# A change to a kernel

A Trainium2 kernel in raw Bass for eight cores. Each change is traced through the code before it is run; then its result is given, and at the end why.

## The inputs

From the reference program:

~~~python
kernel_name = 'mk_vit_tower_d2_tok_img1024_r4_b74220'
~~~

The reference program's inputs, by name, type and shape, before any split over the cores:

~~~text
x: float32 [16, 3, 96, 96]
L0_tok_W1: float32 [768, 256]
L0_tok_b1: float32 [256]
L0_tok_W2: float32 [256, 256]
L0_tok_b2: float32 [256]
L0_attn_qkv_w: float32 [256, 768]
L0_attn_qkv_b: float32 [768]
L0_attn_out_w: float32 [256, 256]
L0_attn_out_b: float32 [256]
L0_attn_w1: float32 [256, 1024]
L0_attn_b1: float32 [1024]
L0_attn_w2: float32 [1024, 256]
L0_attn_b2: float32 [256]
L0_attn_g1: float32 [256]
L0_attn_be1: float32 [256]
L0_attn_g2: float32 [256]
L0_attn_be2: float32 [256]
L0_ffn_shared_up: float32 [2, 128, 256]
L0_ffn_shared_down: float32 [2, 256, 128]
L0_ffn_routed_up: float32 [16, 128, 256]
L0_ffn_routed_down: float32 [16, 256, 128]
L0_ffn_router_w: float32 [16, 256]
L1_attn_Wq: float32 [256, 256]
L1_attn_bq: float32 [256]
L1_attn_Wk: float32 [256, 256]
L1_attn_bk: float32 [256]
L1_attn_Wv: float32 [256, 256]
L1_attn_bv: float32 [256]
L1_attn_Wo: float32 [256, 256]
L1_attn_bo: float32 [256]
L1_ffn_in_proj_w: float32 [4, 768, 256]
L1_ffn_in_proj_b: float32 [4, 768]
L1_ffn_out_proj_w: float32 [4, 256, 256]
L1_ffn_out_proj_b: float32 [4, 256]
L1_ffn_ln1_w: float32 [4, 256]
L1_ffn_ln1_b: float32 [4, 256]
L1_ffn_lin1_w: float32 [4, 1024, 256]
L1_ffn_lin1_b: float32 [4, 1024]
L1_ffn_lin2_w: float32 [4, 256, 1024]
L1_ffn_lin2_b: float32 [4, 256]
L1_ffn_ln2_w: float32 [4, 256]
L1_ffn_ln2_b: float32 [4, 256]
L1_ffn_gate_w: float32 [4, 256]
L1_ffn_gate_b: float32 [4]
~~~

## The kernel

This version passes the check below. Parts that the changes do not touch are left out, as marked.

~~~python
from contextlib import ExitStack
import numpy as np
import concourse.bass as bass
from concourse import mybir
F32 = mybir.dt.float32
ALU = mybir.AluOpType
ACT = mybir.ActivationFunctionType
AX = mybir.AxisListType
P = 128
CORES = 8
IMAGES = 16
IMG = IMAGES // CORES
TOK = 36
T = IMG * TOK
D = 256
C = D // P
HEADS = 16
HD = D // HEADS
PATCH = 768
KP = PATCH // P
# ... lines 21 to 24 left out
BANK = 512
SHARED, ROUTED, TOPK = 2, 16, 4
MOE = SHARED + ROUTED
EXPERTS, TOP2 = 4, 2
LN_EPS = 1e-5
# ... lines 30 to 35 stand in the diff
STACK = max(STACKS)
# ... lines 37 to 43 stand in the diff
def bias_columns():
    names = [("tok_b1", C), ("g1", C), ("be1", C), ("g2", C), ("be2", C), ("l0_b1", FB)]
    for e in range(EXPERTS):
        names += [(f"e{e}_bq", C), (f"e{e}_bk", C), (f"e{e}_bv", C), (f"e{e}_b1", FB),
                  (f"e{e}_g1", C), (f"e{e}_be1", C)]
    at, out = 0, {}
    for name, n in names:
# ... lines 51 to 57 stand in the diff
    for name, n in ROWS.items():
        out[name] = slice(at, at + n)
        at += n
    return out, at
def weight_pieces():
    pieces = [(f"tok_w1{k}", KP // W1_PARTS * D) for k in range(W1_PARTS)]
    pieces += [("tok_w2", C * D), ("l0_qkv", C * 3 * D), ("l0_out", C * D),
# ... lines 65 to 71 stand in the diff
    for name, n in pieces:
        source[name] = slice(at, at + n)
        at += n
    last = f"e{EXPERTS - 1}_qkv"
    held = source[last].start
    for name, n in pieces:
        s = source[name]
# ... lines 79 to 103 stand in the diff
    k[:, K_IDENT:K_IDENT + P] = np.eye(P)
    k[:, K_BLOCK:K_BLOCK + P] = p[:, None] // HD == p[None] // HD
    k[:, K_BLOCK + P:K_HALF] = p[:, None] // HD == np.arange(HC)[None]
    k[:, K_HALF:K_STACK] = p[:, None] // HD % HB == np.arange(HB)[None]
# ... lines 108 to 128 stand in the diff
    source, place, weight_columns, held = weight_pieces()
    with ExitStack() as ctx:
        def sb(name, shape):
            return ctx.enter_context(nc.sbuf_tensor(name, shape, F32))
        def sem(name):
            return ctx.enter_context(nc.semaphore(name))
        a_bank = [ctx.enter_context(nc.psum_tensor(f"a_bank{i}", [P, BANK], F32)) for i in range(3)]
        s_bank = ctx.enter_context(nc.psum_tensor("s_bank", [P, 2, BANK], F32))
        a_bank += [s_bank[:, 0], s_bank[:, 1]]
        f_bank = [ctx.enter_context(nc.psum_tensor(f"f_bank{i}", [P, BANK], F32)) for i in range(3)]
        w = sb("w", [P, held])
        kc = sb("kc", [P, K_SHAPE])
        bias = sb("bias", [P, nbias])
        row = sb("row", [P, nrows])
        first_row = sb("first_row", [P, P])
        zeros = sb("zeros", [P, P])
# ... lines 145 to 156 left out
        xt = sb("xt", [P, C, T])
# ... lines 158 to 162 left out
        def part(partitions, *shape):
            at = taken[0]
            taken[0] = at + int(np.prod(shape))
            assert taken[0] <= HEADS ** 3
            names = "abcd"[:len(shape)]
            return scratch[0:partitions, at:taken[0]].rearrange(
                f"p ({' '.join(names)}) -> p {' '.join(names)}", **dict(zip(names[1:], shape[1:])))
        xp = part(P, KP, T)
        qk_e = part(T, 2 * D)
        qk_pos = part(T, 2 * D)
        vx = part(T, C, IMG, P + HC)
        kv = part(P, C, IMG, P + HC)
        y = part(PADDED, D)
        act_t = scratch[:, 0:MOE * T].rearrange("p (e t) -> p e t", t=T)
        probs = sb("probs", [T, ROUTED])
        gates = sb("gates", [T, ROUTED])
        pick = sb("pick", [T, 4, ROUTED])
# ... lines 180 to 197 stand in the diff
        v_stack = part(STACK * TOK, IMG, D)
        ex = part(PADDED, HEADS, TOK)
        pt = part(STACK * TOK, len(STACKS), PADDED)
# ... lines 201 to 209 left out
        def early_part(*shape):
            nonlocal early
            at, early = early, early + int(np.prod(shape))
# ... lines 213 to 216 left out
        def late_part(*shape, partitions=T):
            nonlocal late
            at, late = late, late + int(np.prod(shape))
            assert late <= late_end
            names = "abc"[:len(shape)]
            return w[0:partitions, at:late].rearrange(
                f"p ({' '.join(names)}) -> p {' '.join(names)}", **dict(zip(names[1:], shape[1:])))
# ... lines 224 to 226 left out
        x1_b = [late_part(D) for _ in range(2)]
        kx.append(late_part(C, HB, T, partitions=P))
        attn_sum = late_part(D)
# ... lines 230 to 237 stand in the diff
        on = sb("on", [PADDED, D])
        ot = sb("ot", [P, C, T])
        x1 = sb("x1", [P, C, T])
        acc = sb("acc", [T, D])
        w_dma = {name: sem(f"{name}_dma") for name in source}
        patch_dma, ident_dma, shape_dma, bias_dma, row_dma, gates_dma = (
            sem(n) for n in ("patch_dma", "ident_dma", "shape_dma", "bias_dma", "row_dma", "gates_dma"))
        zeros_set, row_zero = sem("zeros_set"), sem("row_zero")
        first_row_zero, first_row_set = sem("first_row_zero"), sem("first_row_set")
        norm_centred, norm_ready, norm_ready_act = sem("norm_centred"), sem("norm_ready"), sem("norm_ready_act")
        norm_t_full, norm_t_ready = sem("norm_t_full"), sem("norm_t_ready")
        sum_full = sem("sum_full")
        up_full, hid_ready = sem("up_full"), sem("hid_ready")
        var_ready, rstd_ready = sem("var_ready"), sem("rstd_ready")
        residual_ready = sem("residual_ready")
        half_set, dve_step = sem("half_set"), sem("dve_step")
        tok_full, tok_ready = sem("tok_full"), sem("tok_ready")
        ones_set = sem("ones_set")
        qk_full, v_full = sem("qk_full"), sem("v_full")
        elu_exp, elu_ready = sem("elu_exp"), sem("elu_ready")
        vx_ready, q_t_full, q_t_ready = sem("vx_ready"), sem("q_t_full"), sem("q_t_ready")
        kv_full, kv_ready, y_full, y_ready = sem("kv_full"), sem("kv_ready"), sem("y_full"), sem("y_ready")
        y_t_full, y_t_ready = sem("y_t_full"), sem("y_t_ready")
# ... lines 261 to 272 stand in the diff
        means_ready, logits_full, gate_in, gate_exp, gate_ready = (
            sem(n) for n in ("means_ready", "logits_full", "gate_in", "gate_exp", "gate_ready"))
        gate_t_full, gate_t_ready, base_full, base_ready = (
            sem(n) for n in ("gate_t_full", "gate_t_ready", "base_full", "base_ready"))
        ek_full, eq_full, ev_full, ev_ready = (sem(n) for n in ("ek_full", "eq_full", "ev_full", "ev_ready"))
        ev_copied, ev_dma = sem("ev_copied"), sem("ev_dma")
        q_ready, k_ready = sem("q_ready"), sem("k_ready")
        first_v_full = sem("first_v_full")
        scores_full, scores_in, exp_ready, p_t_full, p_t_ready = (
            sem(n) for n in ("scores_full", "scores_in", "exp_ready", "p_t_full", "p_t_ready"))
        o_full, o_ready, o_t_full, o_t_ready = (sem(n) for n in ("o_full", "o_ready", "o_t_full", "o_t_ready"))
        attn_full, z1_ready, z1_t_full, x1_ready, x1_b_ready = (
            sem(n) for n in ("attn_full", "z1_ready", "z1_t_full", "x1_ready", "x1_b_ready"))
        eup_full, relu_ready = sem("eup_full"), sem("relu_ready")
        gain2_gated, ffn_full, ffn_taken, ffn_centred, acc_ready, out_dma = (
            sem(n) for n in ("gain2_gated", "ffn_full", "ffn_taken", "ffn_centred", "acc_ready", "out_dma"))
        block = ctx.enter_context(nc.Block())
        def weight(name, k, n, cols):
            at = place[name].start + k * n
            return w[:, at + cols.start:at + cols.stop]
        def bc(name, c):
            at = bcol[name][0] + c
            return bias[:, at:at + 1]
        def ident(r, n):
            return kc[r.start:r.stop, K_IDENT + r.start:K_IDENT + r.start + n]
# ... lines 298 to 308 left out
        def routed_place(r):
            if r < ROUTED - 2:
                return [a_bank[0], a_bank[4], a_bank[1], a_bank[3]][r // 2 % 4][0:T, D * (r % 2):D * (r % 2 + 1)]
            return [a_bank[3], f_bank[0]][r - (ROUTED - 2)][0:T, 0:D]
# ... lines 313 to 315 left out
        class Tally:
            def __init__(self, eng):
                self.eng, self.n = eng, {}
# ... lines 319 to 329 stand in the diff
        rstd_of_ffn = [first_root + n for n in (2, 4, 6, 7)]
        @block.sync
        def _(sp):
            def load(name):
# ... lines 334 to 344 left out
            sp.dma_start(kc[:, K_IDENT:K_BLOCK], constants[:, K_IDENT:K_BLOCK]).then_inc(ident_dma, 16)
            for _ in range(2):
                load(next(names))
            sp.dma_start(kc[:, K_BLOCK:], constants[:, K_BLOCK:]).then_inc(shape_dma, 16)
# ... lines 349 to 368 left out
        def _(pool):
            t = Tally(pool)
            def root(n=0):
                t.more(var_ready)
                nc.gpsimd.tensor_tensor(rstd[:, n:n + 1], var_eps[:, n:n + 1], minus_half[:], ALU.pow
                                        ).then_inc(rstd_ready, 1)
            nc.gpsimd.memset(row[:], 0.0).then_inc(row_zero, 1)
            nc.gpsimd.memset(first_row[:], 0.0).then_inc(first_row_zero, 1)
            pool.wait_ge(first_row_zero, 1)
# ... lines 378 to 383 stand in the diff
            root(1)
            pool.wait_ge(shape_dma, 16)
            for i in range(IMG):
                for c in range(C):
                    nc.gpsimd.tensor_copy(vx[:, c, i, P:], kc[tokens, K_IMAGE + i:K_IMAGE + i + 1]
# ... lines 389 to 403 stand in the diff
            pool.wait_ge(norm_ready, 5)
            pool.wait_ge(norm_ready_act, 5)
            for e in range(EXPERTS):
                nc.gpsimd.tensor_tensor(x_ob[:, e], z[:], out_b[:, e], ALU.add).then_inc(x_ob_ready, 1)
            def residual1(e):
                pool.wait_ge(z1_ready, e + 1)
                nc.gpsimd.tensor_tensor(x1_b[e % 2], z[:], gain1[:, e], ALU.mult).then_inc(x1_gained, 1)
                pool.wait_ge(x1_gained, e + 1)
                pool.wait_ge(bias1_ready, 1)
                nc.gpsimd.tensor_tensor(x1_b[e % 2], x1_b[e % 2], bias1[:, e], ALU.add).then_inc(x1_b_ready, 1)
# ... lines 414 to 431 left out
        def _(pe):
            t = Tally(pe)
            def wait_weight(name):
                pe.wait_ge(w_dma[name], 16)
            def project(o, lhs, name, n, cols, kn=C, start=True, stop=True):
                for k in range(kn):
                    last = nc.tensor.matmul(o, lhs[:, k], weight(name, k, n, cols),
                                            start=start and k == 0, stop=stop and k == kn - 1)
                return last
# ... lines 441 to 444 left out
            def stay_warm(o, wait):
                for _ in range(WARM[wait]):
                    nc.tensor.matmul(o[:, 0:P], zeros[:], zeros[:], start=True, stop=True)
            def add_bias(o, name, cols=slice(None)):
                return nc.tensor.matmul(o, first_row[:, 0:o.shape[0]], row[:, rowat[name]][:, cols], start=True, stop=False)
# ... lines 450 to 561 left out
            def moe_up(e, then=None):
                g, j = divmod(e, PER_BANK)
                _, n = UP_GROUPS[g]
# ... lines 565 to 575 left out
            def moe_down(e, c):
# ... lines 577 to 596 left out
                elif r >= 0 and (r % 2 or r == ROUTED - 2):
# ... lines 598 to 601 left out
            for e in range(MOE):
                if e + ahead < MOE:
                    moe_up(e + ahead, e)
                else:
# ... lines 606 to 685 stand in the diff
            t.more(norm_t_ready, C)
            def project_k(e, c):
                wait_weight(f"e{e}_qkv")
# ... lines 689 to 692 left out
                for k in range(C):
                    last = nc.tensor.matmul(k_place(e)[:, T * c:T * (c + 1)],
                                            weight(f"e{e}_qkv", k, 3 * D, slice(D + P * c, D + P * (c + 1))), xt[:, k],
# ... lines 696 to 719 left out
            def project_v(e):
# ... lines 721 to 725 left out
                project(v_place(e), xt, f"e{e}_qkv", 3 * D, slice(2 * D, 3 * D)).then_inc(ev_full, 1)
            def scores(e):
# ... lines 728 to 903 left out
        def _(act_e):
# ... lines 905 to 910 left out
            act_e.dma_start(row[0:1], rows.unsqueeze(0)).then_inc(row_dma, 16)
            def features(o, c):
                return o[:, T * c:T * (c + 1)]
            def scale_chunk():
                t.more(norm_centred)
                act_e.wait_ge(rstd_ready, rstd_of_norm[t.n[norm_centred.name] - 1])
                a.activation(z[:, P:], centred[:, P:], ACT.Identity, scale=rstd[:, 0:1]).then_inc(norm_ready_act, 1)
            def norm_taken(g=None, b=None):
                scale_chunk()
                t.more(norm_t_full)
                if g:
                    a.activation(xt[:, 0], features(a_bank[1], 0), ACT.Identity, scale=bc(g, 0), bias=bc(b, 0)
                                 ).then_inc(norm_t_ready, 1)
                else:
                    a.activation(xt[:, 0], features(a_bank[1], 0), ACT.Copy).then_inc(norm_t_ready, 1)
                t.more(norm_t_full)
            act_e.wait_ge(bias_dma, 16)
            for c in range(C):
                act_e.wait_ge(tok_full, c + 1)
                a.activation(xt[:, c], [a_bank[1], a_bank[0]][c][:, 0:T], ACT.Silu, bias=bc("tok_b1", c)).then_inc(tok_ready, 1)
            norm_taken("g1", "be1")
            nc.scalar.preload_act_table_set("exp_and_others")
            for n, j in enumerate((1, 0)):
                f, bank = slice(D * j, D * (j + 1)), [a_bank[0], f_bank[1]][j][0:T, 0:D]
                act_e.wait_ge(qk_full, n + 1)
                a.activation(qk_e[:, f], bank, ACT.Exp).then_inc(elu_exp, 1)
                a.activation(qk_pos[:, f], bank, ACT.Relu).then_inc(elu_exp, 1)
            act_e.wait_ge(q_t_full, 1)
            a.activation(xt[:].rearrange("p c t -> p (c t)"), a_bank[1][:, 0:C * T], ACT.Copy).then_inc(q_t_ready, 1)
            act_e.wait_ge(y_t_full, 1)
            y_t = a_bank[1][:, 0:C * PADDED].rearrange("p (c r) -> p c r", c=C)
            for i in range(IMG):
                a.activation(xt[:, :, toks_of[i]], y_t[:, :, rows_of[i]], ACT.Copy).then_inc(y_t_ready, 1)
            norm_taken("g2", "be2")
            nc.scalar.preload_act_table_set("gelu_and_others")
            for j in range(FB):
                act_e.wait_ge(up_full, j + 1)
                a.activation(hid[:, j], ffn_bank[j % len(ffn_bank)][:, 0:T], ACT.Gelu, bias=bc("l0_b1", j)).then_inc(hid_ready, 1)
            nc.scalar.preload_act_table_set("exp_and_others")
            norm_taken()
            act_e.wait_ge(router_in, 1)
            a.activation(probs[:], a_bank[3][0:T, 0:ROUTED], ACT.Exp, bias=lim[:, 0:1]).then_inc(router_exp, 1)
            for g in range(MOE // 2):
                act_e.wait_ge(moe_up_full, g + 1)
                a.activation(act_t[:, 2 * g:2 * g + 2].rearrange("p e t -> p (e t)"), f_bank[g % 3][:, 0:2 * T], ACT.Gelu
# ... lines 956 to 979 stand in the diff
                if e == 0:
                    act_e.wait_ge(pads_zero, 2)
                for c in range(C):
                    a.activation(qt[:, e, c, 0:T], features(q_place(e), c), ACT.Identity, bias=bc(f"e{e}_bq", c)
                                 ).then_inc(q_ready, 1)
            def exponentials(e):
                act_e.wait_ge(scores_in, e + 1)
                a.activation(ex[:], ex[:], ACT.Exp, scale=HD ** -0.5).then_inc(exp_ready, 1)
            def probs_t(e):
                act_e.wait_ge(p_t_full, 2 * e + 1)
                a.activation(pt[:, 0:4].rearrange("p g q -> p (g q)"), a_bank[0][0:STACK * TOK, 0:4 * PADDED], ACT.Copy
                             ).then_inc(p_t_ready, 1)
                act_e.wait_ge(p_t_full, 2 * e + 2)
# ... lines 993 to 995 left out
            def outputs_t(e):
                act_e.wait_ge(o_t_full, e + 1)
                for c in range(C):
                    o_t = a_bank[1][:, PADDED * c:PADDED * c + ROW * IMG].rearrange("p (i r) -> p i r", r=ROW)[:, :, 0:TOK]
                    a.activation(ot[:, c].rearrange("p (i t) -> p i t", t=TOK), o_t, ACT.Identity,
                                 bias=bc(f"e{e}_bv", c)).then_inc(o_t_ready, 1)
            def affine1(e):
                act_e.wait_ge(z1_t_full, e + 1)
                for c in range(C):
                    a.activation(x1[:, c], features(a_bank[0], c), ACT.Identity, scale=bc(f"e{e}_g1", c),
                                 bias=bc(f"e{e}_be1", c)).then_inc(x1_ready, 1)
            def copy_v(e):
                act_e.wait_ge(ev_full, e)
                if e > 2:
                    act_e.wait_ge(ev_dma, 16 * IMG * STACK * (e - 2))
                a.activation(v_tok[e % 2], v_place(e), ACT.Copy).then_inc(ev_copied, 1)
            def relu(e, j):
                act_e.wait_ge(eup_full, FB * e + j + 1)
                a.activation(hid[:, j], up_place(j), ACT.Relu, bias=bc(f"e{e}_b1", j)).then_inc(relu_ready, 1)
# ... lines 1015 to 1020 left out
            act_e.wait_ge(gate_in, 1)
            a.activation(gw[:], gw[:], ACT.Exp).then_inc(gate_exp, 1)
# ... lines 1023 to 1053 left out
        def _(dve):
# ... lines 1055 to 1057 left out
            def step(ins):
                done[0] += 1
                ins.then_inc(dve_step, 1)
                dve.wait_ge(dve_step, done[0])
# ... lines 1062 to 1125 left out
            v.tensor_tensor(y.rearrange("p (c s d) -> p c s d", c=C, d=HD),
                            o[:, :, 0:P].rearrange("p c (s d) -> p c s d", d=HD),
                            d2.unsqueeze(3).to_broadcast([PADDED, C, HC, HD]), ALU.mult).then_inc(y_ready, 1)
# ... lines 1129 to 1131 left out
            v.tensor_tensor(h[:], h[:], total, ALU.add).then_inc(residual_ready, 1)
# ... lines 1133 to 1136 left out
            v.tensor_copy(h[:], total).then_inc(residual_ready, 1)
            norm_taken()
            dve.wait_ge(router_full, 1)
            v.tensor_reduce(lim[:], a_bank[3][0:T, 0:ROUTED], AX.X, ALU.max, negate=True).then_inc(router_in, 1)
# ... lines 1141 to 1149 left out
            for r in range(ROUTED):
                if r < ROUTED - 1:
                    dve.wait_ge(routed_full, min(r // 2 + 1, ROUTED // 2 - 1) + (r == ROUTED - 2))
                else:
                    t.more(sum_full)
                if r:
                    dve.wait_ge(routed_summed, r)
                v.scalar_tensor_tensor(h[:], routed_place(r), gates[:, r:r + 1], h[:], ALU.mult, ALU.add
                                       ).then_inc(residual_ready if r == ROUTED - 1 else routed_summed, 1)
            dve.wait_ge(residual_ready, 4)
# ... lines 1160 to 1224 stand in the diff
            v.tensor_copy(h[:], total).then_inc(residual_ready, 1)
            norm_taken()
            dve.wait_ge(norm_t_ready, C * 5)
            tr = xt[:].rearrange("p c (i t) -> p (c i) t", t=TOK)
            v.tensor_copy(xt3[:], tr.unsqueeze(2).to_broadcast([P, C * IMG, STACK, TOK])).then_inc(stacked, 1)
            step(v.tensor_reduce(xm[:].rearrange("p c i -> p (c i)"), tr, AX.X, ALU.add))
            v.tensor_scalar(xm_t[:].rearrange("p c i t -> p (c i) t"),
                            xm[:].rearrange("p c i -> p (c i)").unsqueeze(2).to_broadcast([P, C * IMG, TOK]),
                            1.0 / TOK, None, ALU.mult).then_inc(means_ready, 1)
            def values(e):
# ... lines 1235 to 1245 left out
            def keys(e):
                dve.wait_ge(ek_full, e + 1)
                for c in range(C):
                    v.scalar_tensor_tensor(kx[e][:, c], k_place(e)[:, T * c:T * (c + 1)].unsqueeze(1).to_broadcast([P, HB, T]),
                                           bc(f"e{e}_bk", c), kc[:, K_HALF:K_STACK].unsqueeze(2).to_broadcast([P, HB, T]),
                                           ALU.add, ALU.mult).then_inc(k_ready, 1)
            def shift_scores(e):
                dve.wait_ge(scores_full, 2 * (e + 1))
                s4 = s_bank[0:PADDED, :, 0:C * HB * TOK].rearrange("p b (n k) -> p b n k", k=TOK)
# ... lines 1255 to 1263 left out
            def normalise_out(e):
                dve.wait_ge(o_full, e + 1)
                for r in rows_of:
                    v.tensor_tensor(on[r].rearrange("p (n d) -> p n d", d=HD),
                                    a_bank[2][r, 0:D].rearrange("p (n d) -> p n d", d=HD),
                                    ex_sum[r].unsqueeze(2).to_broadcast([TOK, HEADS, HD]), ALU.mult).then_inc(o_ready, 1)
# ... lines 1270 to 1311 left out
            v.tensor_scalar(gw[:], lg[:, 0:EXPERTS], top[:, 0:1], None, ALU.subtract).then_inc(gate_in, 1)
# ... lines 1313 to 1318 left out
            for e in range(EXPERTS):
# ... lines 1320 to 1324 left out
                else:
# ... lines 1326 to 1330 left out
                    v.scalar_tensor_tensor(gw[:], gw[:], lim[:, 0:1], keep, ALU.mult, ALU.mult).then_inc(gate_ready, 1)
# ... lines 1332 to 1338 left out
                if e == 0:
                    dve.wait_ge(base_full, 1)
                    v.tensor_tensor(acc[:], a_bank[2][0:T, 0:D], h[:], ALU.add).then_inc(base_ready, 1)
                if n + 1 < EXPERTS:
                    values(n + 1)
                    sums(n + 1)
                if e == 0:
                    keys(3)
            ffn_norm(EXPERTS - 1)
            accumulate(EXPERTS - 1)
# ... lines 1349 to 1354 stand in the diff
    import concourse.bacc as bacc
    from concourse.bass_utils import run_bass_kernel_spmd
    a = {k: np.asarray(v) for k, v in inputs.items()}
    patches = a["x"].reshape(CORES, IMG, 3, 6, 16, 6, 16).transpose(0, 2, 4, 6, 1, 3, 5).reshape(CORES, KP, P, T)
    patches = patches.transpose(0, 2, 1, 3)
    order = head_columns(softmax_order())
    ups = np.concatenate([a["L0_ffn_shared_up"], a["L0_ffn_routed_up"]])
    downs = np.concatenate([a["L0_ffn_shared_down"], a["L0_ffn_routed_down"]])
    w = {f"tok_w1{k}": part for k, part in enumerate(np.split(a["L0_tok_W1"], W1_PARTS))}
    w |= {"tok_w2": a["L0_tok_W2"], "l0_qkv": a["L0_attn_qkv_w"], "l0_out": a["L0_attn_out_w"],
          "l0_up": a["L0_attn_w1"], "l0_down": a["L0_attn_w2"]}
    for g, (e, n) in enumerate(UP_GROUPS):
        w[f"moe_up{g}"] = ups[e:e + n].reshape(n * P, D).T
# ... lines 1368 to 1374 stand in the diff
        f = {n: a[f"L1_ffn_{n}"][e] for n in ("in_proj_w", "in_proj_b", "out_proj_w", "out_proj_b", "lin1_w", "lin1_b",
                                              "lin2_w", "lin2_b", "ln1_w", "ln1_b")}
        iw, ib = f["in_proj_w"].T, f["in_proj_b"]
        w[f"e{e}_qkv"] = np.concatenate([iw[:, 0:2 * D], iw[:, 2 * D:][:, order]], axis=1)
        w[f"e{e}_out"] = f["out_proj_w"].T[order]
        w[f"e{e}_up"], w[f"e{e}_down"] = f["lin1_w"].T, f["lin2_w"].T
        vectors |= {f"e{e}_bq": ib[0:D], f"e{e}_bk": ib[D:2 * D], f"e{e}_bv": ib[2 * D:][order],
                    f"e{e}_b1": f["lin1_b"], f"e{e}_g1": f["ln1_w"], f"e{e}_be1": f["ln1_b"]}
    source, _, _, _ = weight_pieces()
# ... lines 1384 to 1390 stand in the diff
        "biases": np.concatenate([vectors[n].reshape(k, P).T for n, (_, k) in bcol.items()], axis=1),
        "rows": np.concatenate([row[n] for n in ROWS]),
        "residuals": np.tile(np.concatenate([a[f"L1_ffn_{n}"].reshape(-1) for n in (
            "out_proj_b", "ln1_w", "ln1_b", "lin2_b", "ln2_w")]), (T, 1)),
        "router": chunks(a["L0_ffn_router_w"].T).reshape(P, C, ROUTED),
        "gate": chunks(a["L1_ffn_gate_w"].T).reshape(P, C, EXPERTS),
# ... lines 1397 to 1408 left out
~~~

## The check

Each version is built for the chip and then run in the instruction-level simulator with its race detector on. The run must end, and the outputs must be finite and agree with the reference within bounds. A version can fail by a data race, a semaphore race, a deadlock, NaN or inf, wrong values, a read of memory that it has not written, or a refusal by the build. The simulator fills memory that was never written with NaN and refuses most reads of bytes that still belong to an earlier tile. The race detector takes semaphore waits and drains, with what follows from them, as order. Queue order serves between TensorE's matmuls and transposes, except in the row-tile case below; on another engine it does not order a compute instruction's write after an earlier compute instruction's read, whatever the distance. It also counts as data races, when nothing orders them, two engines on one PSUM bank and 32-partition quadrant, reads included; two matmuls from different row tiles of one tiling mode into one bank and quadrant; and two Pool instructions in which different Q7 cores both read or both write the same 16 partitions, the cores being counted from each operand's start partition. A wait on an engine's compute instruction covers its earlier compute instructions. Most reads of SBUF or PSUM bytes last written under another tensor's name are refused, padding included.

## Change 1, to the kernel above

~~~diff
--- before.py
+++ after.py
@@ -30,6 +30,7 @@
 ATTN_EPS = 1e-6
 ROW = 64
 PADDED = TOK + ROW
+BLOCK = 32
 HC = P // HD
 HB = HC // 2
 STACKS = [3, 3, 3, 3, 2, 2]
@@ -37,7 +38,7 @@
 STACK_AT = [sum(STACKS[:g]) for g in range(len(STACKS))]
 PER_BANK = BANK // P
 UP_GROUPS = [(e, min(PER_BANK, MOE - e)) for e in range(0, MOE, PER_BANK)]
-WARM = {"load": 11, "part0": 5, "part1": 3, "norm0": 1, "y": 4, "norm1": 9, "norm2": 9, "norm3": 6, "scores": 1, "heads": 5, "rest": 1, "back": 2,
+WARM = {"load": 11, "part0": 5, "part1": 3, "norm0": 1, "y": 4, "norm1": 9, "norm2": 9, "norm3": 4, "probs": 4, "heads": 5, "back": 2,
         "norm4": 8}
 def softmax_order():
     return [c * HC + b * HB + s for b in range(2) for c in range(C) for s in range(HB)]
@@ -51,7 +52,7 @@
         out[name] = (at, n)
         at += n
     return out, at
-ROWS = {"tok_b2": D, "l0_qkv_b": 3 * D, "l0_out_b": D, "l0_b2": D, "l1_qkv_b": 3 * D, "l1_out_b": D,
+ROWS = {"tok_b2": D, "l0_qkv_b": 3 * D, "l0_out_b": D, "l0_b2": D, "l1_qk_b": 2 * D, "l1_v_b": HEADS * BLOCK, "l1_out_b": D,
         "gate_b": EXPERTS}
 def row_places():
     at, out = 0, {}
@@ -65,7 +66,7 @@
                ("l0_up", C * FF), ("l0_down", FB * D)]
     pieces += [(f"moe_up{g}", C * n * P) for g, (_, n) in enumerate(UP_GROUPS)]
     pieces += [(f"moe_down{g}", n * D) for g, (_, n) in enumerate(UP_GROUPS)]
-    pieces += [("l1_qkv", C * 3 * D), ("mix_at", MIX_COLUMNS), ("l1_out", C * D)]
+    pieces += [("l1_qkv", C * 3 * D), ("l1_out", C * D)]
     for e in range(EXPERTS):
         pieces += [(f"e{e}_qkv", C * 3 * D), (f"e{e}_out", C * D), (f"e{e}_up", C * FF), (f"e{e}_down", FB * D)]
     at, source, place = 0, {}, {}
@@ -79,25 +80,19 @@
         place[name] = s if s.start < held else slice(s.start - held + source["l0_down"].start,
                                                      s.stop - held + source["l0_down"].start)
     return source, place, at, held
+GROUPS = P // BLOCK
+SPAN = T // GROUPS
+PAIRS = SPAN // 2
 HALF = HEADS // 2
-FIRST = P // 2
-REST = T - FIRST
-QUERIES = HALF + 1
-SUMMED = 5
-GROUP = 4
-SPAN = 5
-HALVES = 2
-MIX_COLUMNS = 2 * HALVES * 2 * IMG * SPAN + HALVES * IMG * 2 * TOK
-assert REST * HEADS == P
 K_IDENT = 0
 K_BLOCK = K_IDENT + P
 K_HALF = K_BLOCK + P + HC
 K_STACK = K_HALF + HB
 K_IMAGE = K_STACK + D
 K_FIRST = K_IMAGE + IMG
-K_ROLE = K_FIRST + ROUTED
-K_GROUP = K_ROLE + HEADS // 4
-K_SHAPE = K_GROUP + GROUP
+K_OWN = K_FIRST + ROUTED
+K_OTHER = K_OWN + 2
+K_SHAPE = K_OTHER + 2
 def shape_constants():
     k = np.zeros((P, K_SHAPE), np.float32)
     p = np.arange(P)
@@ -108,21 +103,11 @@
     place = np.concatenate([np.arange(n) for n in STACKS])
     k[:, K_STACK:K_IMAGE] = p[:, None] // TOK == np.repeat(place, HD)[None]
     k[:, K_IMAGE:K_FIRST] = p[:, None] // TOK == np.arange(IMG)[None]
-    k[:, K_FIRST:K_ROLE] = np.arange(ROUTED)[None] != 0
-    k[:, K_ROLE:K_GROUP] = p[:, None] // REST % (HEADS // 4) == np.arange(HEADS // 4)[None]
-    k[:, K_GROUP:K_SHAPE] = p[:, None] % GROUP == np.arange(GROUP)[None]
+    k[:, K_FIRST:K_OWN] = np.arange(ROUTED)[None] != 0
+    own = p[:, None] % 2 == np.arange(2)[None]
+    k[:, K_OWN:K_OTHER] = own
+    k[:, K_OTHER:K_SHAPE] = np.where(own, 0, -1000)
     return k
-def mix_places():
-    first = np.zeros((P, 2, HALVES, IMG, 2, SPAN), np.float32)
-    for p in range(P):
-        b, i, s = p // FIRST, p % FIRST // TOK, p % FIRST % TOK
-        for odd in range(2):
-            first[p, odd, (odd + s // GROUP) % HALVES, i, b, (s + GROUP * odd) // (2 * GROUP)] = 1
-    rest = np.zeros((P, HALVES, IMG, 2 * TOK), np.float32)
-    for p in range(P):
-        at = TOK * (p // REST) + FIRST - TOK + p % REST
-        rest[p, at // GROUP % HALVES, IMG - 1, at // (2 * GROUP)] = 1
-    return np.concatenate([first.reshape(P, -1), rest.reshape(P, -1)], axis=1)
 def build_tower(nc, patches, weights, biases, rows, residuals, router, gate, be2, constants, out):
     bcol, nbias = bias_columns()
     rowat, nrows = row_places()
@@ -180,18 +165,15 @@
         top = sb("top", [T, 8])
         lim = sb("lim", [T, 1])
         taken[0] = 0
-        heads_prod = part(P, QUERIES, HEADS, HD)
-        q_sb = part(P, HALF, HD)
-        q_rest = part(P, HD)
-        hs = part(P, QUERIES, HEADS)
-        hlim = part(P, QUERIES)
-        heads_o = part(P, QUERIES, HD)
-        omask = part(P, HALF, GROUP, HD)
-        omask_rest = part(P, GROUP, HD)
-        share = part(P, HALF, GROUP)
-        pe_prod = heads_prod[:, 0:SUMMED].rearrange("p a b d -> p (a b d)").rearrange("p (s a b) -> p s a b", a=SUMMED, b=HEADS)
-        x_first = part(P, C, P)
-        x_rest = part(P, C, P)
+        q_t, k_t, v_t = (part(P, HEADS * BLOCK) for _ in range(3))
+        v_pairs, p_t = (part(P, PAIRS * BLOCK) for _ in range(2))
+        p_exp = part(P, PAIRS, HEADS, 2)
+        even_scores, shifted = (part(P, PAIRS, HEADS) for _ in range(2))
+        row_max = part(P, PAIRS)
+        o_rows = part(P, HEADS, BLOCK)
+        o_sum = part(P, HEADS)
+        o_heads = part(P, D)
+        x_pad = sb("x_pad", [P, C, P])
         taken[0] = 0
         xt3 = part(P, C * IMG, STACK, TOK)
         kx = [part(P, C, HB, T) for _ in range(EXPERTS - 1)]
@@ -230,8 +212,6 @@
         ffn_sum = late_part(D)
         v_tok = [late_part(D) for _ in range(2)]
         v_copies = late_part(IMG, D, partitions=STACK * TOK)
-        k_sb = late_part(HEADS, HD, partitions=P)
-        v_sb = late_part(HD, HEADS, partitions=P)
         qt = sb("qt", [P, EXPERTS, C, PADDED])
         mx = sb("mx", [PADDED, HEADS])
         ex_sum = sb("ex_sum", [PADDED, HEADS])
@@ -261,12 +241,11 @@
         router_full, router_in, router_exp = sem("router_full"), sem("router_in"), sem("router_exp")
         moe_up_full, moe_gelu = sem("moe_up_full"), sem("moe_gelu")
         shared_full, routed_full, routed_summed = sem("shared_full"), sem("routed_full"), sem("routed_summed")
-        rest_step = sem("rest_step")
-        rest_out, dve_products, pe_sums = sem("rest_out"), sem("dve_products"), sem("pe_sums")
-        q_copied, first_copied, pool_products = sem("q_copied"), sem("first_copied"), sem("pool_products")
-        rest_ready, heads_full, heads_in, heads_exp, heads_out = (
-            sem(n) for n in ("rest_ready", "heads_full", "heads_in", "heads_exp", "heads_out"))
-        mix_full, mix_ready = sem("mix_full"), sem("mix_ready")
+        x_pad_zero, heads_full, heads_t, heads_scored = (
+            sem(n) for n in ("x_pad_zero", "heads_full", "heads_t", "heads_scored"))
+        heads_in, heads_exp, heads_summed, heads_out = (
+            sem(n) for n in ("heads_in", "heads_exp", "heads_summed", "heads_out"))
+        out_t_full, out_t_ready = sem("out_t_full"), sem("out_t_ready")
         stacked, pads_zero, x_ob_ready = sem("stacked"), sem("pads_zero"), sem("x_ob_ready")
         attn_taken, residual_dma, bias1_ready, x1_gained = (
             sem(n) for n in ("attn_taken", "residual_dma", "bias1_ready", "x1_gained"))
@@ -319,11 +298,12 @@
             def more(self, s, by=1):
                 self.n[s.name] = self.n.get(s.name, 0) + by
                 self.eng.wait_ge(s, self.n[s.name])
-        score_sums = a_bank[3][:, 0:SUMMED * HEADS].rearrange("p (a h) -> p a h", h=HEADS)
-        value_sums = a_bank[1][:, 0:SUMMED * HD].rearrange("p (a d) -> p a d", d=HD)
-        mixed = a_bank[0][:, 0:IMG * 2 * TOK]
-        on_pe, not_on_pe = slice(0, SUMMED), slice(SUMMED, QUERIES)
-        on_pool = slice(SUMMED, HALF)
+        pair_scores = a_bank[3][:, 0:PAIRS * BLOCK]
+        flat_out = a_bank[4]
+        def spread(o):
+            return o.rearrange("p (b t) -> p b t", t=BLOCK)[:, :, 0:SPAN]
+        def quadrant(n):
+            return slice(BLOCK * n, BLOCK * (n + 1))
         rstd_of_norm = [1, 3, 4, 5, 6]
         first_root = rstd_of_norm[-1] + 1
         rstd_of_attn = [first_root + n for n in (0, 1, 3, 5)]
@@ -378,6 +358,7 @@
             nc.gpsimd.memset(first_row[0:1], 1.0).then_inc(first_row_set, 1)
             nc.gpsimd.memset(minus_half[:], -0.5).then_inc(half_set, 1)
             pool.wait_ge(half_set, 1)
+            nc.gpsimd.memset(x_pad[:], 0.0).then_inc(x_pad_zero, 1)
             for pad in (qt, on):
                 nc.gpsimd.memset(pad[:], 0.0).then_inc(pads_zero, 1)
             root()
@@ -389,15 +370,6 @@
                                           .to_broadcast([T, HC])).then_inc(ones_set, 1)
             for _ in range(3):
                 root()
-            cube = [P, HALF - SUMMED, HEADS, HD]
-            pool.wait_ge(q_copied, 1)
-            pool.wait_ge(first_copied, 1)
-            nc.gpsimd.tensor_tensor(heads_prod[:, on_pool], q_sb[:, on_pool].unsqueeze(2).to_broadcast(cube),
-                                    k_sb.unsqueeze(1).to_broadcast(cube), ALU.mult).then_inc(pool_products, 1)
-            pool.wait_ge(first_copied, 2)
-            pool.wait_ge(heads_exp, 1)
-            nc.gpsimd.tensor_tensor(heads_prod[:, on_pool], hs[:, on_pool].unsqueeze(2).to_broadcast(cube),
-                                    v_sb.unsqueeze(1).to_broadcast(cube), ALU.mult).then_inc(pool_products, 1)
             pool.wait_ge(residual_dma, 16 * 5)
             nc.gpsimd.tensor_tensor(bias1, bias1, bias2, ALU.add).then_inc(bias1_ready, 1)
             root()
@@ -606,80 +578,54 @@
                     for c in range(C):
                         moe_down(e, c)
             pe.wait_ge(routed_summed, ROUTED - 4)
-            q_first, k_first, v_first = a_bank[0][:, 0:P], f_bank[1][:, 0:D], f_bank[2][:, 0:D]
-            halves = [(slice(FIRST * b, FIRST * (b + 1)), slice(P * b, P * (b + 1))) for b in range(2)]
-            for r, f in halves:
-                add_bias(q_first[r], "l1_qkv_b", f)
-            add_bias(k_first, "l1_qkv_b", slice(D, 2 * D))
-            add_bias(v_first, "l1_qkv_b", slice(2 * D, 3 * D))
-            k_rest, q_rest_bank, v_rest = s_bank[:, 1, 0:D], f_bank[0][:, 0:D // 4], f_bank[0][:, 0:D]
-            quarters = [(slice(P // 4 * n, P // 4 * (n + 1)), slice(D // 4 * n, D // 4 * (n + 1))) for n in range(4)]
-            add_bias(k_rest, "l1_qkv_b", slice(D, 2 * D))
+            heads_bank = [a_bank[0][:, 0:D], f_bank[1][:, 0:D]]
+            for j in range(2):
+                add_bias(heads_bank[j], "l1_qk_b", slice(D * j, D * (j + 1)))
+            add_bias(f_bank[2][:], "l1_v_b")
+            for n in range(BANK // P):
+                nc.tensor.matmul(flat_out[:, P * n:P * (n + 1)], first_row[:], first_row[:], start=True, stop=True)
             pe.wait_ge(residual_ready, 4)
             stay_warm(f_bank[0], "norm3")
             norm_transposed()
             wait_weight("l1_qkv")
             t.more(norm_t_ready, C)
-            project(k_first, x_first, "l1_qkv", 3 * D, slice(D, 2 * D), start=False).then_inc(heads_full, 1)
-            for r, f in halves:
-                last = project(q_first[r], x_first[:, :, r], "l1_qkv", 3 * D, f, start=False)
+            for j in range(2):
+                project(heads_bank[j], x_pad, "l1_qkv", 3 * D, slice(D * j, D * (j + 1)), start=False).then_inc(heads_full, 1)
+            v_heads = f_bank[2][:].rearrange("p (g e) -> p g e", e=BLOCK)[:, :, 0:HD]
+            for k in range(C):
+                last = nc.tensor.matmul(v_heads, x_pad[:, k], weight("l1_qkv", k, 3 * D, slice(2 * D, 3 * D)
+                                                                     ).rearrange("p (g d) -> p g d", d=HD),
+                                        start=False, stop=k == C - 1)
             last.then_inc(heads_full, 1)
-            for r, f in quarters:
-                nc.tensor.matmul(q_rest_bank[r], first_row[:, r], row[:, rowat["l1_qkv_b"]][:, f], start=True, stop=False)
-            pe.wait_ge(rest_ready, C)
-            for k in range(C):
-                for r, f in quarters:
-                    nc.tensor.matmul(q_rest_bank[r], x_rest[:, k, r], weight("l1_qkv", k, 3 * D, f),
-                                     start=False, stop=k == C - 1)
-            project(k_rest, x_rest, "l1_qkv", 3 * D, slice(D, 2 * D), start=False).then_inc(heads_full, 1)
-            project(v_first, x_first, "l1_qkv", 3 * D, slice(2 * D, 3 * D), start=False).then_inc(heads_full, 1)
-            stay_warm(a_bank[3], "scores")
-            def sum_products(o):
-                for n in range(HD):
-                    for r in (slice(0, P // 2), slice(P // 2, P)):
-                        last = nc.tensor.matmul(o[r], ident(r, P // 2), pe_prod[r, n].rearrange("p a b -> p (a b)"),
-                                                start=n == 0, stop=n == HD - 1)
-                last.then_inc(pe_sums, 1)
-            pe.wait_ge(dve_products, 1)
-            sum_products(score_sums)
-            pe.wait_ge(rest_step, 1)
-            add_bias(v_rest, "l1_qkv_b", slice(2 * D, 3 * D))
-            project(v_rest, x_rest, "l1_qkv", 3 * D, slice(2 * D, 3 * D), start=False).then_inc(heads_full, 1)
-            pe.wait_ge(residual_ready, 4)
+            pe.wait_ge(heads_t, 2)
+            for n in range(PAIRS):
+                for r in range(GROUPS):
+                    dims = slice(BLOCK * r, BLOCK * r + HD)
+                    last = nc.tensor.matmul(pair_scores[quadrant(r), quadrant(n)], q_t[dims, quadrant(n)],
+                                            k_t[dims, quadrant(n)], start=True, stop=True)
+            last.then_inc(heads_scored, 1)
             add_bias(total, "l1_out_b")
             add_residual(total, h[:])
-            pe.wait_ge(q_copied, 1)
-            stay_warm(a_bank[0], "heads")
-            pe.wait_ge(dve_products, 2)
-            sum_products(value_sums)
-            wait_weight("mix_at")
-            at = weight("mix_at", 0, 0, slice(0, MIX_COLUMNS - HALVES * IMG * 2 * TOK)).rearrange(
-                "p (o f i b m) -> p o f i b m", o=2, f=HALVES, i=IMG, b=2)
-            at_rest = weight("mix_at", 0, 0, slice(MIX_COLUMNS - HALVES * IMG * 2 * TOK, MIX_COLUMNS)).rearrange(
-                "p (f c) -> p f c", f=HALVES)
-            columns = mixed.rearrange("p (i b m) -> p i b m", i=IMG, b=2)
-            def mix(n):
-                first = TOK * n // (2 * GROUP)
-                for f in range(HALVES):
-                    last = nc.tensor.matmul(columns[P // 2 * f:P // 2 * (f + 1), :, :, first:first + SPAN],
-                                            omask[:, n].rearrange("p g d -> p (g d)"), at[:, n % 2, f],
-                                            start=False, stop=n == 0)
-                return last
-            pe.wait_ge(rest_out, 1)
-            for f in range(HALVES):
-                nc.tensor.matmul(mixed[P // 2 * f:P // 2 * (f + 1)], omask_rest.rearrange("p g d -> p (g d)"), at_rest[:, f],
-                                 start=True, stop=False)
-            stay_warm(f_bank[1], "rest")
+            stay_warm(f_bank[0], "probs")
+            pe.wait_ge(heads_t, 4)
+            for n in range(PAIRS):
+                for turn in range(2):
+                    for r in range(GROUPS):
+                        half = (r + turn) % 2
+                        places = flat_out[quadrant(2 * (r // 2) + half), 0:HALF * TOK].rearrange("p (h t) -> p h t", t=TOK)
+                        at = SPAN * (r % 2) + 2 * n
+                        probs_t_pair = p_t[quadrant(r), BLOCK * n + HEADS * half:BLOCK * n + HEADS * (half + 1)]
+                        last = nc.tensor.matmul(places[:, :, at:at + 2], v_pairs[quadrant(r), quadrant(n)],
+                                                probs_t_pair.rearrange("p (h t) -> p h t", t=2), start=True, stop=True)
+            last.then_inc(heads_summed, 1)
+            stay_warm(f_bank[0], "heads")
             pe.wait_ge(heads_out, 1)
-            for n in range(HALF - 1, SUMMED - 1, -1):
-                mix(n)
-            pe.wait_ge(heads_out, 2)
-            for n in range(SUMMED - 1, -1, -1):
-                last = mix(n)
-            last.then_inc(mix_full, 1)
-            stay_warm(f_bank[1], "back")
+            for c in range(C):
+                nc.tensor.transpose([a_bank[1], a_bank[0]][c][:, 0:T].rearrange("p (b t) -> p b t", t=SPAN),
+                                    o_heads[:, P * c:P * (c + 1)], spread(kc[:, K_IDENT:K_IDENT + P])).then_inc(out_t_full, 1)
+            stay_warm(f_bank[0], "back")
             wait_weight("l1_out")
-            pe.wait_ge(mix_ready, 1)
+            pe.wait_ge(out_t_ready, C)
             project(total, xt, "l1_out", D, slice(0, D), start=False).then_inc(sum_full, 1)
             stay_warm(f_bank[0], "norm4")
             norm_transposed()
@@ -956,24 +902,17 @@
                              ).then_inc(moe_gelu, 1)
             nc.scalar.preload_act_table_set("exp_and_others")
             scale_chunk()
-            for c in range(C):
-                t.more(norm_t_full)
-                if c == 0:
-                    a.activation(x_first[:, c].rearrange("p (b t) -> p b t", b=2),
-                                 a_bank[1][:, 0:FIRST].unsqueeze(1).to_broadcast([P, 2, FIRST]), ACT.Copy
-                                 ).then_inc(norm_t_ready, 1)
-                    a.activation(x_rest[:, c].rearrange("p (a t) -> p a t", a=HEADS),
-                                 a_bank[1][:, FIRST:T].unsqueeze(1).to_broadcast([P, HEADS, REST]), ACT.Copy
-                                 ).then_inc(rest_ready, 1)
-            act_e.wait_ge(heads_full, 1)
-            a.activation(k_sb.rearrange("p a d -> p (a d)"), f_bank[1][:, 0:D], ACT.Copy).then_inc(first_copied, 1)
-            act_e.wait_ge(heads_full, 4)
-            a.activation(v_sb, f_bank[2][:, 0:D].rearrange("p (a d) -> p d a", d=HD), ACT.Copy).then_inc(first_copied, 1)
-            for n, own in enumerate((not_on_pe, on_pe)):
-                act_e.wait_ge(heads_in, n + 1)
-                a.activation(hs[:, own], hs[:, own], ACT.Exp, scale=HD ** -0.5).then_inc(heads_exp, 1)
-            act_e.wait_ge(mix_full, 1)
-            a.activation(xt[:], mixed.rearrange("p (m c) -> p c m", c=C), ACT.Copy).then_inc(mix_ready, 1)
+            t.more(norm_t_full)
+            act_e.wait_ge(x_pad_zero, 1)
+            a.activation(spread(x_pad[:, 0]), a_bank[1][:, 0:T].rearrange("p (b t) -> p b t", t=SPAN), ACT.Copy
+                         ).then_inc(norm_t_ready, 1)
+            t.more(norm_t_full)
+            act_e.wait_ge(heads_in, 1)
+            for b in range(2):
+                a.activation(p_exp[:, :, :, b], shifted, ACT.Exp, scale=HD ** -0.5, bias=kc[:, K_OTHER + b:K_OTHER + b + 1]
+                             ).then_inc(heads_exp, 1)
+            act_e.wait_ge(out_t_full, 1)
+            a.activation(xt[:, 0], a_bank[1][:, 0:T], ACT.Copy).then_inc(out_t_ready, 1)
             norm_taken()
             def queries(e):
                 act_e.wait_ge(eq_full, e + 1)
@@ -1160,65 +1099,34 @@
             variance(h[:])
             norm(h[:])
             t.more(norm_t_full, C)
-            v.tensor_copy(x_first[:, 1].rearrange("p (b t) -> p b t", b=2),
-                          a_bank[3][:, 0:FIRST].unsqueeze(1).to_broadcast([P, 2, FIRST])).then_inc(norm_t_ready, 1)
-            v.tensor_copy(x_rest[:, 1].rearrange("p (a t) -> p a t", a=HEADS),
-                          a_bank[3][:, FIRST:T].unsqueeze(1).to_broadcast([P, HEADS, REST])).then_inc(rest_ready, 1)
-            def heads_of(o):
-                return o.rearrange("p (a d) -> p a d", d=HD)
-            def shifted(own, scores):
-                n = own.stop - own.start
-                step(v.tensor_reduce(hlim[:, own], scores, AX.X, ALU.max))
-                v.tensor_tensor(hs[:, own], scores, hlim[:, own].unsqueeze(2).to_broadcast([P, n, HEADS]), ALU.subtract
-                                ).then_inc(heads_in, 1)
-            def masked(own, values):
-                cube = [P, own.stop - own.start, GROUP, HD]
-                v.tensor_tensor(omask[:, own], values.unsqueeze(2).to_broadcast(cube),
-                                share[:, own].unsqueeze(3).to_broadcast(cube), ALU.mult).then_inc(heads_out, 1)
-            cube, square, quarter = [P, HD, SUMMED, HEADS], [P, HEADS, HD], [P, HEADS // 4, HD]
-            dve.wait_ge(heads_full, 2)
-            v.tensor_copy(q_sb.rearrange("p a d -> p (a d)"), a_bank[0][:, 0:P]).then_inc(q_copied, 1)
-            dve.wait_ge(q_copied, 1)
-            dve.wait_ge(first_copied, 1)
-            v.tensor_tensor(pe_prod, q_sb[:, on_pe].rearrange("p a d -> p d a").unsqueeze(3).to_broadcast(cube),
-                            heads_of(f_bank[1][:, 0:D]).rearrange("p b d -> p d b").unsqueeze(2).to_broadcast(cube),
-                            ALU.mult).then_inc(dve_products, 1)
+            dve.wait_ge(x_pad_zero, 1)
+            v.tensor_copy(spread(x_pad[:, 1]), a_bank[3][:, 0:T].rearrange("p (b t) -> p b t", t=SPAN)).then_inc(norm_t_ready, 1)
+            def by_pairs(o):
+                return o.rearrange("p (n h t) -> p h n t", h=HEADS, t=2)
+            def doubled(o):
+                return o.rearrange("p (h d) -> p h d", d=HD).unsqueeze(2).to_broadcast([P, HEADS, 2, HD])
+            for n, (bank, t_heads) in enumerate(((a_bank[0], q_t), (f_bank[1], k_t))):
+                dve.wait_ge(heads_full, n + 1)
+                v.transpose(by_pairs(t_heads), doubled(bank[:, 0:D])).then_inc(heads_t, 1)
             dve.wait_ge(heads_full, 3)
-            rest_q = heads_prod[:, HALF, 0:HEADS // 4]
-            v.tensor_tensor(rest_q, heads_of(f_bank[0][:, 0:D // 4]),
-                            kc[:, K_ROLE:K_GROUP].unsqueeze(2).to_broadcast(quarter), ALU.mult).then_inc(rest_step, 1)
-            dve.wait_ge(rest_step, 1)
-            step(v.tensor_reduce(q_rest, rest_q.rearrange("p a d -> p d a"), AX.X, ALU.add))
-            step(v.tensor_tensor(heads_prod[:, HALF], q_rest.unsqueeze(1).to_broadcast(square),
-                                 heads_of(s_bank[:, 1, 0:D]), ALU.mult))
-            v.tensor_reduce(hs[:, HALF], heads_prod[:, HALF], AX.X, ALU.add)
-            dve.wait_ge(pool_products, 1)
-            step(v.tensor_reduce(hs[:, on_pool], heads_prod[:, on_pool], AX.X, ALU.add))
-            shifted(not_on_pe, hs[:, not_on_pe])
-            dve.wait_ge(pe_sums, 1)
-            shifted(on_pe, score_sums)
-            dve.wait_ge(heads_exp, 1)
-            dve.wait_ge(heads_full, 5)
-            v.tensor_tensor(heads_prod[:, HALF], hs[:, HALF].unsqueeze(1).to_broadcast(square),
-                            heads_of(f_bank[0][:, 0:D]).rearrange("p b d -> p d b"), ALU.mult)
-            dve.wait_ge(first_copied, 2)
+            step(v.transpose(by_pairs(v_t), f_bank[2][:].rearrange("p (h n t) -> p h n t", h=HEADS, t=2)))
+            dve.wait_ge(heads_scored, 1)
+            s4 = pair_scores.rearrange("p (n h t) -> p n h t", h=HEADS, t=2)
+            step(v.tensor_scalar(even_scores, s4[:, :, :, 0], kc[:, K_OWN:K_OWN + 1], None, ALU.mult))
+            step(v.scalar_tensor_tensor(shifted, s4[:, :, :, 1], kc[:, K_OWN + 1:K_OWN + 2], even_scores, ALU.mult, ALU.add))
+            step(v.tensor_reduce(row_max, shifted, AX.X, ALU.max))
+            v.tensor_tensor(shifted, shifted, row_max.unsqueeze(2).to_broadcast([P, PAIRS, HEADS]), ALU.subtract
+                            ).then_inc(heads_in, 1)
+            v.transpose(v_pairs, v_t[:, 0:PAIRS * BLOCK]).then_inc(heads_t, 1)
             dve.wait_ge(heads_exp, 2)
-            cube = [P, HEADS, SUMMED, HD]
-            v.tensor_tensor(pe_prod, hs[:, on_pe].rearrange("p a b -> p b a").unsqueeze(3).to_broadcast(cube),
-                            heads_of(f_bank[2][:, 0:D]).unsqueeze(2).to_broadcast(cube), ALU.mult).then_inc(dve_products, 1)
-            step(v.tensor_reduce(hlim, hs, AX.X, ALU.add))
-            step(v.reciprocal(hlim, hlim))
-            group = kc[:, K_GROUP:K_SHAPE]
-            v.tensor_tensor(share, hlim[:, 0:HALF].unsqueeze(2).to_broadcast([P, HALF, GROUP]),
-                            group.unsqueeze(1).to_broadcast([P, HALF, GROUP]), ALU.mult)
-            step(v.tensor_reduce(heads_o[:, HALF], heads_prod[:, HALF], AX.X, ALU.add))
-            v.scalar_tensor_tensor(omask_rest, heads_o[:, HALF].unsqueeze(1).to_broadcast([P, GROUP, HD]), hlim[:, HALF:],
-                                   group.unsqueeze(2).to_broadcast([P, GROUP, HD]), ALU.mult, ALU.mult).then_inc(rest_out, 1)
-            dve.wait_ge(pool_products, 2)
-            step(v.tensor_reduce(heads_o[:, on_pool], heads_prod[:, on_pool], AX.X, ALU.add))
-            masked(on_pool, heads_o[:, on_pool])
-            dve.wait_ge(pe_sums, 2)
-            masked(on_pe, value_sums)
+            v.transpose(p_t, p_exp.rearrange("p n h t -> p (n h t)")).then_inc(heads_t, 1)
+            dve.wait_ge(heads_summed, 1)
+            step(v.transpose(o_rows, flat_out.rearrange("p (s j) -> p j s", j=HEADS)))
+            step(v.reciprocal(o_sum, o_rows[:, :, HD]))
+            v.tensor_tensor(o_heads.rearrange("p (j d) -> p j d", d=HD), o_rows[:, :, 0:HD],
+                            o_sum.unsqueeze(2).to_broadcast([P, HEADS, HD]), ALU.mult).then_inc(heads_out, 1)
+            dve.wait_ge(out_t_full, 2)
+            v.tensor_copy(xt[:, 1], a_bank[0][:, 0:T]).then_inc(out_t_ready, 1)
             t.more(sum_full)
             variance(total)
             norm(total)
@@ -1349,6 +1257,9 @@
 def chunks(w):
     k = w.shape[0] // P
     return w.reshape(k, P, -1).transpose(1, 0, 2).reshape(P, -1)
+def padded_heads(b):
+    ones = np.ones((HEADS, 1), np.float32)
+    return np.concatenate([b.reshape(HEADS, HD), ones, 0 * ones.repeat(BLOCK - HD - 1, 1)], axis=1).reshape(-1)
 def head_columns(order):
     return np.concatenate([np.arange(HD * n, HD * (n + 1)) for n in order])
 def kernel(**inputs):
@@ -1368,7 +1279,6 @@
         w[f"moe_down{g}"] = downs[e:e + n].transpose(0, 2, 1).reshape(n * P, D)
     w["l1_qkv"] = np.concatenate([a[f"L1_attn_W{n}"].T for n in "qkv"], axis=1)
     w["l1_out"] = a["L1_attn_Wo"].T
-    w["mix_at"] = mix_places()
     vectors = {"tok_b1": a["L0_tok_b1"], "g1": a["L0_attn_g1"], "be1": a["L0_attn_be1"],
                "g2": a["L0_attn_g2"], "be2": a["L0_attn_be2"], "l0_b1": a["L0_attn_b1"]}
     for e in range(EXPERTS):
@@ -1384,7 +1294,7 @@
     bcol, _ = bias_columns()
     row = {"tok_b2": a["L0_tok_b2"], "l0_qkv_b": a["L0_attn_qkv_b"], "l0_out_b": a["L0_attn_out_b"],
            "l0_b2": a["L0_attn_b2"],
-           "l1_qkv_b": np.concatenate([a["L1_attn_bq"], a["L1_attn_bk"], a["L1_attn_bv"]]),
+           "l1_qk_b": np.concatenate([a["L1_attn_bq"], a["L1_attn_bk"]]), "l1_v_b": padded_heads(a["L1_attn_bv"]),
            "l1_out_b": a["L1_attn_bo"], "gate_b": a["L1_ffn_gate_b"]}
     shared = {
         "weights": np.concatenate([chunks(w[n]) for n in source], axis=1),
~~~

### Trace

1. The hunks in order.
- Constants: `BLOCK = 32`, changed `WARM` keys, `ROWS` with `l1_qk_b` (512) and `l1_v_b` (512), `mix_at` gone from the weight pieces.
- `GROUPS`=4, `SPAN`=18, `PAIRS`=9; `K_OWN`/`K_OTHER` columns replace role/group; `mix_places` removed.
- Scratch parts `q_t` to `o_heads` and a new `x_pad`; `k_sb`, `v_sb` removed.
- Semaphores: `x_pad_zero`, `heads_*`, `out_t_*`. Views: `pair_scores` on `a_bank[3]`, `flat_out` on `a_bank[4]`.
- Pool: a memset of `x_pad`; both products removed.
- PE: the layer-1 attention section rewritten (projections, pair scores, pair values, transposes).
- ACT: copy into `x_pad`, two Exps, a copy into `xt[:, 0]`. DVE: 32×32 transposes, selection, normalising, copy into `xt[:, 1]`.
- Host: `padded_heads` builds the value bias.

2. Space. Scratch is capped at 16³ = 4096 columns. The new parts take 3·512 + 2·288 + 288 + 2·144 + 9 + 512 + 16 + 256 = 3481. `x_pad` adds 1 KiB per partition and `row` grows from 768 to 1024 columns for this layer, another 1 KiB, while `w` loses 368 columns (1472 bytes). The growth is below 1 KiB in all.

3. Is `x_pad` fully written before PE reads it? The Pool memset increments `x_pad_zero`. ACT and DVE each wait for it before writing their 4×18 columns, and both increment `norm_t_ready`, for which PE waits with `t.more(norm_t_ready, C)`. The 14 padding columns per block hold zeros, so padding rows get the bias only. Closed.

4. Projections. `add_bias(f_bank[2][:], "l1_v_b")` writes all 512 columns: per head 16 biases, a one at column 16, then 15 zeros. The value matmuls write `[:, :, 0:HD]` with `start=False`, so they add to the biases and leave the one. Q and K go to `a_bank[0]` and `f_bank[1]`. `a_bank[0]` last held routed outputs 8 and 9, and the wait for `routed_summed` 12 covers them. `flat_out` held 10 and 11, which the same wait covers.

5. Are the DVE transposes laid out as the matmuls expect? For head h, `doubled` gives one 32-column block of two copies of 16 dims. The output view gives `q_t[32r + d, 32n + 2h + t] = q[token 2n+t, h, d]`. For n=0, h=0 the columns are 0 and 1; for n=8, h=15 they are 286 and 287. `k_t` matches, and `v_t` holds 32 value rows including the one. After `v_pairs`, quadrant rows are (h, t) and columns are e. The layouts agree. Element counts agree too, 512 in and 512 out; whether the builder demands equal shapes is not shown.

6. Pair scores. At n=0, r=0 the operands sit on partitions 0:16 and the output is `pair_scores[0:32, 0:32]`; at r=3 the operands start at 96 and the output at 96. Row tile r always writes quadrant r. Do different row tiles meet in one bank and quadrant here? They do not, since only the diagonal tiles are used. `heads_t` reaches 2 first, after Q and K.

7. Selection. Row parity is the token t, since the row is 32r + 2h + t. `K_OWN` picks the even or the odd key column and the sum keeps the own token. `shifted` is at most 0. The Exp adds 0 or -1000, so the other token gets exp of at most -1000, which is 0. Every DVE read-after-write here goes through `step`, a wait; the last subtraction is released by `heads_in`. `p_t` waits for `heads_exp` 2. `heads_t` reaches 3 on `v_pairs` and 4 on `p_t`, as PE expects.

8. Pair values. The lines are
`half = (r + turn) % 2`,
`places = flat_out[quadrant(2 * (r // 2) + half), 0:HALF * TOK]`,
`nc.tensor.matmul(places[:, :, at:at + 2], v_pairs[quadrant(r), quadrant(n)], ...)`.
Operands start at partition 32r with K=32, so the row tile is r. Output quadrants for n=0:
- turn 0: r=0→0, r=1→1, r=2→2, r=3→3.
- turn 1: r=0→1, r=1→0, r=2→3, r=3→2.
Thus row tile 0 writes quadrant 0 of `a_bank[4]`, then row tile 1 writes quadrant 0 of the same bank, at columns offset by 18. The middle trip n=4 and the last, n=8, repeat this.

9. Does anything order those two? All 72 matmuls are issued in this loop with no wait between them. Only the last carries an increment, `heads_summed`. The columns are disjoint (`at` 0 against 18), but the collision unit is the bank and quadrant. Three other matmuls stand between the two uses, yet the check does not take queue order across row tiles. The Trainium skill's PSUM page likewise says two TensorE writes from different row tiles of one tiling mode into one bank and quadrant raise the collision error, and its TensorE page describes row tiles running at once. The distance gained from `turn` is spacing, not a wait. No full-array matmul falls inside the loop either. All are 32-row, 32-column tiles, so one tiling mode. This is a data race under the stated check.

10. The rest. `flat_out` is prefilled with ones in all 512 columns, so the DVE transpose reads no unwritten bytes, and the padding rows divide by 1. Column h·36+t of a half gives row f//16 and slot f%16, with 288/16 = 18 rows, which fits `SPAN`. `o_sum` reads entry 16, the sum of probabilities. The output transposes use `spread(ident)`, so columns 18b+s pick rows 32b+s. `out_t_ready` gets one increment from ACT and one from DVE, matching `C`=2. The removed Pool waits leave with their products. No value fault or cycle appears.

11. Weighing. Arithmetic, counts and space hold as far as the printed lines go. The crossing of row tiles in step 8 appears on every trip of the loop and no semaphore separates it, so the forecast is a data race reported in `flat_out`. The smaller doubt is a builder refusal of a transpose's 4-D operands, which no printed line supports.

Verdict before the run: it fails with a data race (chance of passing: 14 in 100).

### Result

The version failed with a data race.

~~~text
PsumBankConflict: PSUM bank conflict (core 0): PE WRITE(s_bank) and the earlier PE WRITE(s_bank) both use PSUM bank 4, partitions 32-63, and nothing orders them: the earlier instruction is PE instruction #258 and engine PE is only synchronized with PE instructions through #250. PSUM collision: two Tensor Engine matmuls from different row tiles (stationary operands at SBUF partitions 32 and 0, tiling mode 32x32) write the same PSUM bank quadrant (partitions 32-63 and 32-63) without ordering. The PE array runs different row tiles of one tiling mode concurrently; on trn2 this is NRT error 1004 (PSUM_COLLISION) at 4 or more fp32 columns per matmul and silently wrong sums at 1-2 columns.
Prior Instruction I-641 :  PE Matmult out=[dt.float32@s_bank_set+33298:[[1024, 32], [36, 8], [1, 2]]] in=[dt.float32@scratch_set+132912:[[4096, 32], [1, 16]], dt.float32@scratch_set+132608:[[4096, 32], [1, 32]]] start_tensor_calc=True stop_tensor_calc=True tile_size=(32, 32) tile_position=(32, 32) 
Current Instruction I-644 :  PE Matmult out=[dt.float32@s_bank_set+33280:[[1024, 32], [36, 8], [1, 2]]] in=[dt.float32@scratch_set+1840:[[4096, 32], [1, 16]], dt.float32@scratch_set+1536:[[4096, 32], [1, 32]]] start_tensor_calc=True stop_tensor_calc=True tile_size=(32, 32) tile_position=(0, 32) 
~~~

## Trying a fix

Steps 8 and 9 found this: PE instruction I-641 (row tile 32, turn 0) and I-644 (row tile 0, turn 1) both write bank 4, partitions 32-63. A completion wait must separate the turns; making `turn` outermost needs only one.

~~~diff
--- before.py
+++ after.py
@@ -609,6 +609,8 @@
             stay_warm(f_bank[0], "probs")
             pe.wait_ge(heads_t, 4)
-            for n in range(PAIRS):
-                for turn in range(2):
+            for turn in range(2):
+                if turn:
+                    pe.wait_ge(heads_summed, 1)
+                for n in range(PAIRS):
                     for r in range(GROUPS):
                         half = (r + turn) % 2
@@ -617,6 +619,6 @@
                         probs_t_pair = p_t[quadrant(r), BLOCK * n + HEADS * half:BLOCK * n + HEADS * (half + 1)]
                         last = nc.tensor.matmul(places[:, :, at:at + 2], v_pairs[quadrant(r), quadrant(n)],
-                                                probs_t_pair.rearrange("p (h t) -> p h t", t=2), start=True, stop=True)
-            last.then_inc(heads_summed, 1)
+                                            probs_t_pair.rearrange("p (h t) -> p h t", t=2), start=True, stop=True)
+                last.then_inc(heads_summed, 1)
             stay_warm(f_bank[0], "heads")
             pe.wait_ge(heads_out, 1)
@@ -1121,5 +1123,5 @@
             dve.wait_ge(heads_exp, 2)
             v.transpose(p_t, p_exp.rearrange("p n h t -> p (n h t)")).then_inc(heads_t, 1)
-            dve.wait_ge(heads_summed, 1)
+            dve.wait_ge(heads_summed, 2)
             step(v.transpose(o_rows, flat_out.rearrange("p (s j) -> p j s", j=HEADS)))
             step(v.reciprocal(o_sum, o_rows[:, :, HD]))
~~~

Within one turn each quadrant belongs to a single row tile, and the wait covers all 36 earlier matmuls before the tiles cross over. The second increment follows that wait, and DVE now waits for both. No storage is added and every output address stays the same. The remaining risk is a later fault that the first report hid, in the transposes or the values; it weighs less than the closed race. Chance of passing: 85 in 100.

The patched version stopped with an error in the simulator.

~~~text
ValueError: I-719: in transpose mode, the moving operand (rhs / identity) has 72 elements per partition, fewer than its 128 partitions. The simulator supports that only with bfloat16 data and 128 partitions in it and in out, the one case measured on a chip; otherwise give it as many elements per partition as partitions
~~~

### A second try, on top of the first

The first fault is gone: no conflict on bank 4 is reported, and the run now stops at I-719, which the race had hidden. The message gives a moving operand of 72 elements per partition on 128 partitions in transpose mode. That is `spread(kc[:, K_IDENT:K_IDENT + P])`: 4 blocks of 18 columns, passed by the change to `nc.tensor.transpose` with the float32 `o_heads`. The trace's step 10 checked which rows it picks, not this limit. This repair keeps the selection of 72 rows without transpose mode. An ordinary matmul with `o_heads` stationary and the same moving operand computes that product. A full 128-column transpose would need both copies into `xt` to drop the padding instead.

~~~diff
--- before.py
+++ after.py
@@ -624,6 +624,7 @@
             pe.wait_ge(heads_out, 1)
             for c in range(C):
-                nc.tensor.transpose([a_bank[1], a_bank[0]][c][:, 0:T].rearrange("p (b t) -> p b t", t=SPAN),
-                                    o_heads[:, P * c:P * (c + 1)], spread(kc[:, K_IDENT:K_IDENT + P])).then_inc(out_t_full, 1)
+                nc.tensor.matmul([a_bank[1], a_bank[0]][c][:, 0:T].rearrange("p (b t) -> p b t", t=SPAN),
+                                 o_heads[:, P * c:P * (c + 1)], spread(kc[:, K_IDENT:K_IDENT + P]),
+                                 start=True, stop=True).then_inc(out_t_full, 1)
             stay_warm(f_bank[0], "back")
             wait_weight("l1_out")
~~~

Each output column is one row of `o_heads` times one plus zeros, so the result keeps its layout and `out_t_full` still reaches 2. An ordinary matmul sums over the padding rows as well, so they must be finite: they come from the ones in `flat_out` and divide to 1. Banks and waits are unchanged. What remains is a fault in later code that has not yet been reached, or a value error from the attention layout; both look less likely than a pass. Chance of passing: 86 in 100.

The patched version passed the check.

The pass confirms the wait between turns together with the plain matmul; the second hunk was never run without the first, and the patched version was not run on a chip. The patch cures both faults. It gives up any overlap of turn 0 with turn 1, and transpose mode for these two outputs. The 32-row tiles, the padded layout and the DVE transposes stay.

## Why change 1 failed

The deciding rule is the one in step 9, from the message and the Trainium skill's PSUM page: between different row tiles of one tiling mode that write one bank and quadrant, queue order is not enough. The wait works because the increment comes with a matmul's completion and matmuls complete in program order.

Before the change, `mix` contracted over all 128 partitions, and `sum_products` paired each half of the rows with the same half of the output. No second row tile entered a quadrant there.

The race hid a second fault, whose rule is the simulator's: outside one bfloat16 case, the moving operand of a transpose-mode matmul needs as many elements per partition as partitions. An ordinary matmul has no such limit and may select fewer columns.

On trn2 the collision would show: the message gives error 1004 at 4 or more columns, and each matmul here writes 16. For the short transpose, no run shows what a chip would do.

The trace in hindsight. Steps 8 and 9 decided the first result, and what they say of the crossing quadrants and the missing wait holds. Step 9 is false in "Three other matmuls stand between the two uses": for the reported pair two stand between, r=2 and r=3 of turn 0; for r=0 and then r=1 on quadrant 0, the pair that step 8 names, four do, r=1 to r=3 of turn 0 and r=0 of turn 1. The build had accepted the 4-D DVE operands that step 11 doubted. Step 10 followed the rows and columns of the output transposes but did not ask whether transpose mode takes 72 columns on 128 partitions. The patched version keeps that selection in an ordinary matmul.

To carry over. When small matmuls are packed by row tile, tabulate row tile against output quadrant for every trip, and require a completion wait or an explicit drain wherever a second row tile of the same tiling mode enters the same bank and quadrant, even at disjoint columns. Check the shape of a transpose's moving operand apart from the rows it selects.
